# A change to a kernel

A Trainium2 kernel in raw Bass. Each change is traced through the code before it is run; then its result is given, and at the end why.

## The inputs

From the reference program:

~~~python
kernel_name = 'mk_adaln_ffn_d2_seqx_r4_9d24b6'
~~~

The reference program's inputs, by name, type and shape:

~~~text
x: float32 [128, 64, 1024]
itok_B_0_15: int32 [128]
itok_B_6_15: int32 [128]
L0_cond_weights: float32 [16, 64, 64]
L0_ffn_Wq: float32 [64, 1024]
L0_ffn_Wr: float32 [48, 64]
L0_ffn_aux_keys: float32 [256, 64]
L0_ffn_aux_values: float32 [256, 1024]
L0_ffn_Wvd: float32 [64, 1024]
L0_ffn_Wvu: float32 [1024, 64]
L0_ffn_Wu1: float32 [256, 1024]
L0_ffn_bu1: float32 [256]
L0_ffn_Wu2: float32 [1, 256]
L0_ffn_bu2: float32 [1]
L0_ffn_gate_w1: float32 []
L0_ffn_gate_bias: float32 []
L0_ffn_log_rel: float32 [256]
L1_cond_base_weight: float32 [1024, 1024]
L1_cond_base_bias: float32 [1024]
L1_cond_lora_A_w: float32 [32, 16, 1024]
L1_cond_lora_B_w: float32 [32, 1024, 16]
L1_ffn_W_base: float32 [1024, 1024]
L1_ffn_b_base: float32 [1024]
L1_ffn_enc0: float32 [32, 1024]
L1_ffn_enc1: float32 [8, 1024]
L1_ffn_coefs0: float32 [3, 1024, 32]
L1_ffn_coefs1: float32 [3, 1024, 8]
L1_ffn_mask0: bool [3, 1024, 32]
L1_ffn_mask1: bool [3, 1024, 8]
~~~

## The kernel

This version passes the check below. Parts that the changes do not touch are left out, as marked.

~~~python
from contextlib import ExitStack
import numpy as np
import concourse.bass as bass
from concourse import mybir
F32 = mybir.dt.float32
F32R = mybir.dt.float32r
I32 = mybir.dt.int32
U8 = mybir.dt.uint8
ALU = mybir.AluOpType
ACT = mybir.ActivationFunctionType
AX = mybir.AxisListType
P = 128
BATCH, CH, HID = 128, 64, 1024
NT = BATCH * CH // P
KC = HID // P
HALF = HID // 2
NCOND = 16
NLORA, RANK = 32, 16
NUNC = HID // 4
BOT = 64
RDIM = 48
NSLOT = 256
RENC = 40
NEXP = 3
GRP = RANK
NUG, NQG = NUNC // GRP, BOT // GRP
HQW = NUNC + BOT
PAW = HQW + 2 * RANK
LBLK = NLORA * RANK // P
LPB = NLORA // LBLK
NEG = -1.0e30
REPLACED = -3.0e38
VAR_A = 16
TANH_C = 0.7978845608028654
def f(ap):
    return ap.bitcast(F32)
def product3(pe, out, a_hi, a_lo, b_hi, b_lo, start, stop, skip=False):
    pe.matmul(out, a_hi, b_hi, start=start, stop=False, skip_group_check=skip)
    pe.matmul(out, a_hi, b_lo, start=False, stop=False, skip_group_check=skip)
    return pe.matmul(out, a_lo, b_hi, start=False, stop=stop, skip_group_check=skip)
def wait_apart(eng, spacer, signal, count):
# ... lines 42 to 44 left out
def known_positive(count):
    return not isinstance(count, int) or count > 0
def build(nc, t):
    with ExitStack() as top:
        def sem(name):
            return top.enter_context(nc.semaphore(name))
# ... lines 51 to 57 stand in the diff
        pair = [top.enter_context(nc.psum_tensor(f"pair{n}", [P, HID], F32)) for n in range(4)]
        g = {}
        for name, shape, dt in (
            ("ident", [P, P], F32), ("ident_r", [P, P], F32R), ("lora_mask", [2 * RANK, P], F32),
            ("ones", [P, P], F32), ("spacer", [1, 1], F32),
# ... lines 63 to 71 left out
        for name, shape, dt in (
            ("v_x", [P, 2, HID], F32), ("v_hi", [P, 2, HID], F32R), ("v_lo", [P, 2, HID], F32R),
            ("v_w", [P, 4, 2, P], F32R), ("v_stats", [P, 2, 12], F32), ("v_mv", [P, 2, 2], F32),
        ):
            v[name] = tile(vstack, name, shape, dt)
        v["x_loaded"] = [sem(f"v_x_loaded{r}") for r in range(2)]
        v["w_loaded"] = [sem(f"v_w_loaded{r}") for r in range(4)]
        for name in ("v_hi_ready", "v_lo_ready", "v_mm_done", "v_bn_done", "v_aggr_done", "v_var_ready"):
            v[name] = sem(name)
        v["psum"] = pair[0:2]
        kstack = top.enter_context(ExitStack())
        k_hi, k_lo = setup_block(nc, t, g, v, pair, sem, tile, kstack)
        m_hi = tile(top, "m_hi", [P, KC, HID], F32R, side="right")
        m_lo = tile(top, "m_lo", [P, KC, HID], F32R, side="right")
        fold_block(nc, t, g, v, pair, sem, tile, k_hi, k_lo, m_hi, m_lo)
        kstack.close()
        vstack.close()
        main_block(nc, t, g, pair, sem, tile, m_hi, m_lo)
def var_load(sp, t, g, v, n, slot):
# ... lines 91 to 101 left out
    sp.dma_start(v["v_x"][:, s, :], bass.AP(t["x"].tensor, x_off, [[HID, P], [1, HID]])
                 ).then_inc(v["x_loaded"][s], 16)
    if known_positive(used):
        sp.wait_ge(v["v_mm_done"], used)
    for b in range(2):
        src = bass.AP(t["w_kinds"].tensor, offs[b], [[4 * CH, CH], [CH, 2], [1, CH]])
        sp.dma_start(f(v["v_w"][b * CH:(b + 1) * CH, slot, :, b * CH:(b + 1) * CH]), src
                     ).then_inc(v["w_loaded"][slot], 16)
def var_hi(act, v, n, slot):
    s = slot % 2
    act.wait_ge(v["x_loaded"][s], (n - s) * 8 + 16)
    if known_positive(n - 1):
        act.wait_ge(v["v_mm_done"], n - 1)
    act.copy(v["v_hi"][:, s, :], v["v_x"][:, s, :]).then_inc(v["v_hi_ready"], 1)
def var_lo(pool, v, n, slot):
    s = slot % 2
    ready = n + 1 if isinstance(n, int) else pool.snap(n + 1)
    pool.wait_ge(v["v_hi_ready"], ready)
    pool.tensor_tensor(v["v_lo"][:, s, :], v["v_x"][:, s, :], f(v["v_hi"][:, s, :]),
                       ALU.subtract).then_inc(v["v_lo_ready"], 1)
def var_mm(pe, v, n, slot):
    s = slot % 2
    pe.wait_ge(v["v_lo_ready"], n + 1)
    pe.wait_ge(v["w_loaded"][slot], quarter_count(n, slot))
    if known_positive(n - 1):
        pe.wait_ge(v["v_bn_done"], n - 1)
    w_hi, w_lo = v["v_w"][:, slot, 0, :], v["v_w"][:, slot, 1, :]
    out = v["psum"][s]
    for h in range(2):
        c = slice(h * HALF, (h + 1) * HALF)
        last = product3(pe, out[:, c], w_hi, w_lo, v["v_hi"][:, s, c], v["v_lo"][:, s, c], True, True)
    last.then_inc(v["v_mm_done"], 1)
def quarter_count(n, slot):
    return (n - slot) * 8 + 32
def var_stats(dve, spacer, g, v, n, slot):
    s = slot % 2
    dve.wait_ge(v["v_mm_done"], n + 1)
    if known_positive(n - 1):
        dve.wait_ge(v["v_aggr_done"], n - 1)
    dve.bn_stats(v["v_stats"][:, s, 0:6], v["psum"][s][:, 0:HALF])
    dve.bn_stats(v["v_stats"][:, s, 6:12], v["psum"][s][:, HALF:HID]).then_inc(v["v_bn_done"], 1)
    if known_positive(n - 1):
        dve.wait_ge(v["v_var_ready"], n - 1)
    wait_apart(dve, spacer, v["v_bn_done"], n + 1)
# ... lines 146 to 209 stand in the diff
                    ids = [sp.value_load(g["cond_ids"][:, 2 * n + b:2 * n + b + 1], min_val=0,
                                         max_val=NCOND - 1) for b in range(2)]
                    for b in range(2):
                        off = sp.snap(ids[b] * (CH * 4 * CH))
# ... lines 214 to 351 stand in the diff
                chain = [0]
                def link(ins):
                    chain[0] += 1
                    ins.then_inc(s["s_chain"], 1)
                    dve.wait_ge(s["s_chain"], chain[0])
# ... lines 357 to 362 stand in the diff
                dve.tensor_scalar(router[:, 0:NSLOT], small[:, 0:NSLOT], float(RDIM) ** -0.5, None, ALU.mult)
                link(dve.tensor_scalar(router[:, NSLOT:], keys[:], float(BOT) ** -0.5, None, ALU.mult))
                link(dve.tensor_copy(g["router_a"][:], router[:]))
# ... lines 366 to 399 stand in the diff
        blk_raw = tile(st, "blk_raw", [P, KC, P])
        blk_hi = tile(st, "blk_hi", [P, 2, KC, P], F32R)
        blk_lo = tile(st, "blk_lo", [P, 2, KC, P], F32R)
# ... lines 403 to 407 left out
        s = {n: sem(n) for n in names}
# ... lines 409 to 411 left out
        with nc.Block() as block:
            @block.sync
            def _(sp):
# ... lines 415 to 417 left out
                def load_block(b):
                    split = b if isinstance(b, int) else sp.snap(b)
                    off = b * (P * HID) if isinstance(b, int) else sp.snap(b * (P * HID))
                    if known_positive(b):
                        sp.wait_ge(s["blo_ready"], split)
# ... lines 423 to 436 left out
            def _(act):
                def block_hi(b, i):
                    act.wait_ge(s["raw_loaded"], b * 16 + 16)
                    act.copy(blk_hi[:, i], blk_raw[:]).then_inc(s["bhi_ready"], 1)
# ... lines 441 to 457 left out
                def evac_bk(b):
                    def go(z):
                        if b:
                            act.wait_ge(s["bk_stored"], b * 32)
                        act.copy(bk_hi[:], z[:]).then_inc(s["evac_hi_ready"], 1)
                    return go
                def store(b):
                    act.wait_ge(s["banks_free"], b + 3)
                    for part, src in (("bk_hi", bk_hi), ("bk_lo", bk_lo)):
                        act.dma_start(t[part][b * P:(b + 1) * P, :], f(src[:])).then_inc(s["bk_stored"], 16)
# ... lines 468 to 480 left out
            def _(pool):
                def row_lo(b, q):
                    var_lo(pool, v, b * per + (VAR_A + q), q % per)
                def split(b, i):
                    ready = b + 1 if isinstance(b, int) else pool.snap(b + 1)
                    pool.wait_ge(s["bhi_ready"], ready)
                    pool.tensor_tensor(blk_lo[:, i], blk_raw[:], f(blk_hi[:, i]), ALU.subtract
                                       ).then_inc(s["blo_ready"], 1)
# ... lines 489 to 505 left out
            def _(pe):
# ... lines 507 to 533 left out
            def _(dve):
                spacer = g["spacer"][:]
                def one(b, i, lo, hi, beside=None):
# ... lines 537 to 541 left out
                    dve.tensor_tensor(lo, zpair[i][:], f(hi), ALU.subtract).then_inc(s["banks_free"], 1)
                def const_step(b, q):
                    n = b * per + q
                    k, src = n // 2, (k_hi, k_lo)[n % 2]
# ... lines 546 to 549 left out
                    dve.scalar_tensor_tensor(part[:], f(src[:, k, :]), bb[:, k:k + 1], part[:], ALU.mult,
                                             ALU.add).then_inc(s["c_chain"], 1)
                def m_rows(b):
                    return [m[:, bass.ds(b - LBLK, 1), :].rearrange("p a n -> p (a n)") for m in (m_lo, m_hi)]
                part = g["const_part"]
                dve.memset(part[:], 0.0).then_inc(s["part_cleared"], 1)
# ... lines 556 to 558 left out
                with dve.Fori(0, KC // 2) as j:
                    b = j * 2 + LBLK
                    one(b, 0, *m_rows(b))
                    one(b + 1, 1, *m_rows(b + 1))
def main_block(nc, t, g, pair, sem, tile, m_hi, m_lo):
    with ExitStack() as st:
# ... lines 565 to 571 stand in the diff
            ("rhs_a", [P, HID], F32R), ("rhs_b", [P, 2, HID], F32R), ("rhs_c", [P, 2, HID], F32R),
            ("bd", [P, 2, 4, P], F32R), ("wa", [P, 2, 2, 2, RANK], F32R),
            ("lhs_a", [P, P], F32R), ("lhs_b", [P, P], F32R), ("lhs_c", [P, P], F32R),
            ("query", [P, P], F32R), ("q_a", [P, P], F32R), ("q_b", [P, P], F32R),
            ("u_sb", [P, P], F32R), ("e_t", [P, 2, P], F32), ("hm", [2 * RANK, P], F32),
# ... lines 577 to 584 left out
        ):
            b[name] = tile(st, "t_" + name, shape, dt)
        def wu_raw():
# ... lines 588 to 593 stand in the diff
            first = 2 + NUG + half * (NQG // 2)
            return b["narrow"][:, first:first + NQG // 2, part].rearrange("p g k r -> p g (k r)")
        col = b["col"]
# ... lines 597 to 601 left out
        A_GROUP = (0, 2 + NUG + NQG)
# ... lines 603 to 608 left out
        loaded = {n: [sem(f"{n}_loaded{p}") for p in range(2)] for n in ("xt", "lora")}
        moved = [sem(f"out_slot_moved{p}") for p in range(2)]
        names = ("wq_in row_in gate_in const_cleared const_done const_hi_ready const_placed lvu_ready ln_ready lsum1_ready "
                 "mean_done norm_ready wu_hi_ready wu_split wq_hi_ready wq_split cleared "
                 "v_mm_ready va_ready vb_ready gates_ready m_chain "
                 "xhi_ready xlo_ready s1a_done s1b_done mixq_done qt_done score_done et_done u_done ut_done "
                 "h_done out_done pa_hi_ready pa_lo_ready pm_hi0_ready pm_hi1_ready pm_lo0_ready pm_lo1_ready "
                 "q_hi_ready q_split z_ready z2_ready arg_ready tanh_ready gelu_ready lsum_ready "
                 "ltanh_ready unc_ready clip_ready scaled_ready unorm_ready gtanh_ready gate_ready gated_ready "
# ... lines 618 to 640 stand in the diff
                                          max_val=NCOND - 1) for n in range(2)]
# ... lines 642 to 648 stand in the diff
                        sp.wait_ge(s["out_done"], used)
                    done = loaded["lora"][p]
                    for n in range(2):
# ... lines 652 to 660 stand in the diff
                                     ).then_inc(done, 16)
                        bk_h = bass.AP(t["bk_hi"].tensor, bk_off[n], [[HID, RANK], [1, HID]])
                        bk_l = bass.AP(t["bk_lo"].tensor, bk_off[n], [[HID, RANK], [1, HID]])
                        for base, dst, src in ((BOT, "rhs_b", bk_h), (BOT + 2 * RANK, "rhs_b", bk_h),
                                               (0, "rhs_c", bk_l)):
                            r0 = base + n * RANK
                            sp.dma_start(f(b[dst][r0:r0 + RANK, p, :]), src).then_inc(done, 16)
                def store(j, p):
                    off = sp.snap(j * (P * HID)) if not isinstance(j, int) else j * P * HID
# ... lines 670 to 708 left out
            def has_old(n):
                return not isinstance(n, int) or n > 0
            def arrived(n, p, each):
                return (n - p) * (each // 2) + each
# ... lines 713 to 721 stand in the diff
                split_x(0, 0)
                for p in range(2):
                    act.wait_ge(moved[p], 16)
                act.copy(wu_groups(0), wu_raw()).then_inc(s["wu_hi_ready"], 1)
                act.wait_ge(s["wq_in"], 32)
                act.copy(wq_groups(0, 0), wq_raw(0))
                act.copy(wq_groups(1, 0), wq_raw(1)).then_inc(s["wq_hi_ready"], 1)
# ... lines 729 to 735 left out
                act.copy(b["rhs_a"][:], out_ps[:]).then_inc(s["va_ready"], 1)
                act.wait_ge(s["gates_ready"], 1)
                def step(n, p):
                    if has_old(n):
                        act.wait_ge(s["s1b_done"], n)
                        act.copy(b["pm_hi"][:, 0:HALF], pm_ps[:, 0:HALF]).then_inc(s["pm_hi0_ready"], 1)
                        act.copy(b["pm_hi"][:, HALF:], pm_ps[:, HALF:]).then_inc(s["pm_hi1_ready"], 1)
                        act.wait_ge(s["ut_done"], n)
                        act.copy(b["lhs_a"][:], misc_ps[:, 0:P])
                        act.copy(b["lhs_b"][0:BOT, :], misc_ps[0:BOT, 0:P]).then_inc(s["ut_ready"], 1)
                    if has_new(n):
                        act.wait_ge(s["s1a_done"], n + 1)
                        act.copy(b["pa_hi"][:, p, :], pa_ps[:, 0:PAW]).then_inc(s["pa_hi_ready"], 1)
                    if not isinstance(n, int) or n + 1 < NT:
                        split_x(n + 1, 1 - p)
                    if has_old(n):
                        act.wait_ge(s["out_done"], n)
                        act.wait_ge(moved[1 - p], arrived(n - 1, 1 - p, 16))
                        act.copy(b["out_sb"][:, 1 - p, :], out_ps[:]).then_inc(s["out_ready"], 1)
                    if has_new(n):
                        act.wait_ge(s["qt_done"], n + 1)
                        act.copy(b["q_a"][:], misc_ps[:, 0:P])
                        act.copy(b["q_b"][0:BOT, :], misc_ps[0:BOT, 0:P]).then_inc(s["qt_ready"], 1)
# ... lines 759 to 776 left out
                        act.activation(c1(UNC), c1(LTANH), ACT.Identity, scale=1.25,
                                       bias=g["norm_var"][:, bass.ds(n, 1)]).then_inc(s["unc_ready"], 1)
# ... lines 779 to 782 left out
            @block.gpsimd
            def _(pool):
                pool.memset(f(b["bd"][:]), 0.0).then_inc(s["cleared"], 1)
# ... lines 786 to 791 stand in the diff
                def step(n, p):
                    if not isinstance(n, int) or n + 1 < NT:
                        split_x(n + 1, 1 - p)
                steps(pool, step)
            @block.tensor
            def _(pe):
# ... lines 798 to 810 left out
                def step(n, p):
                    o = 1 - p
                    if has_new(n):
                        pe.wait_ge(s["xlo_ready"], n + 1)
                        pe.wait_ge(loaded["lora"][p], arrived(n, p, LPT))
# ... lines 816 to 909 left out
            def _(dve):
                spacer = g["spacer"][:]
                chain = [0]
                def link(ins):
                    chain[0] += 1
                    ins.then_inc(s["m_chain"], 1)
                    dve.wait_ge(s["m_chain"], chain[0])
# ... lines 917 to 958 left out
                def step(n, p):
# ... lines 960 to 983 left out
                    if has_new(n):
# ... lines 985 to 998 left out
                        wait_apart(dve, spacer, s["score_done"], n + 1)
                        dve.max(b["top8"][:], score_ps[:, 0:NSLOT]).then_inc(s["top8_ready"], 1)
                        wait_apart(dve, spacer, s["top8_ready"], n + 1)
# ... lines 1002 to 1006 left out
                        wait_apart(dve, spacer, s["penalty_ready"], n + 1)
# ... lines 1008 to 1032 left out
                        dve.tensor_scalar(c1(GATE), c1(GTANH), 0.5, 0.5, ALU.mult, ALU.add).then_inc(s["gate_ready"], 1)
# ... lines 1034 to 1038 left out
                        dve.tensor_tensor(c1(SCALE), c1(GATED), c1(RSUM), ALU.mult).then_inc(s["scale_ready"], 1)
# ... lines 1040 to 1050 left out
def kernel(**inputs):
# ... lines 1052 to 1059 left out
    lora_a = a["L1_cond_lora_A_w"]
    lora_b = a["L1_cond_lora_B_w"]
    coefs = np.concatenate([a["L1_ffn_coefs0"], a["L1_ffn_coefs1"]], axis=2)
    masks = np.concatenate([a["L1_ffn_mask0"], a["L1_ffn_mask1"]], axis=2).view(np.uint8)
# ... lines 1064 to 1066 left out
    wvu = chunks(a["L0_ffn_Wvu"])
    data = {
# ... lines 1069 to 1073 left out
        "ident": np.eye(P, dtype=np.float32),
        "lora_mask": np.kron(np.eye(2), np.ones((RANK, CH))).astype(np.float32),
        "wvu": np.concatenate([wvu, wvu], axis=2),
# ... lines 1077 to 1083 stand in the diff
        "masks": np.ascontiguousarray(expert(masks)).view(np.int32),
        "enc": np.concatenate([a["L1_ffn_enc0"], a["L1_ffn_enc1"]], axis=0),
        "fourier": fourier_matrix(HID).reshape(KC, P, HID),
        "w_base_t": a["L1_ffn_W_base"].T.reshape(KC, P, HID),
# ... lines 1088 to 1101 left out
    for name, value in data.items():
        value = np.ascontiguousarray(value)
        arrays["in_" + name] = value
        aps[name] = nc.dram_tensor("in_" + name, value.shape, mybir.dt.from_np(value.dtype),
                                   kind="ExternalInput").ap()
# ... lines 1107 to 1110 left out
~~~

## The check

Each version is built for the chip and then run in the instruction-level simulator with its race detector on. The run must end, and the outputs must be finite and agree with the reference within bounds. A version can fail by a data race, a semaphore race, a deadlock, NaN or inf, wrong values, a read of memory that it has not written, or a refusal by the build. The simulator fills memory that was never written with NaN and refuses most reads of bytes that still belong to an earlier tile.

## Change 1, to the kernel above

~~~diff
--- before.py
+++ after.py
@@ -51,7 +51,6 @@
         def tile(stack, name, shape, dt=F32, side="left"):
             return stack.enter_context(nc.sbuf_tensor(name, shape, dt, side=side))
         t["w_kinds"] = nc.dram_tensor("w_kinds", (NCOND, CH, 4, CH), F32, kind="Internal").ap()
-        t["a_split"] = nc.dram_tensor("a_split", (NLORA, P, 2, KC, RANK), F32, kind="Internal").ap()
         t["wa_split"] = nc.dram_tensor("wa_split", (NLORA, P, 2, RANK), F32, kind="Internal").ap()
         t["bk_hi"] = nc.dram_tensor("bk_hi", (NLORA * RANK, HID), F32, kind="Internal").ap()
         t["bk_lo"] = nc.dram_tensor("bk_lo", (NLORA * RANK, HID), F32, kind="Internal").ap()
@@ -146,64 +145,83 @@
     dve.bn_aggr(v["v_mv"][:, s, :], v["v_stats"][:, s, :]).then_inc(v["v_aggr_done"], 1)
     dve.wait_ge(v["v_aggr_done"], n + 1)
     dve.tensor_copy(g["var"][:, bass.ds(n, 1)], v["v_mv"][:, s, 1:2]).then_inc(v["v_var_ready"], 1)
+BESIDE = {1: ("K", 1), 2: ("K", 2), 3: ("K", 3), 4: ("WA", 0), 5: ("K", 4), 6: ("K", 5), 7: ("WA", 1),
+          8: ("K", 6), 9: ("K", 7), 10: ("WA", 2), 11: ("VD", 0), 12: ("WA", 3)}
 def setup_block(nc, t, g, v, pair, sem, tile, kstack):
-    with ExitStack() as right, ExitStack() as early:
-        fourier = tile(right, "fourier", [P, KC, HID], F32, "right")
-        kf = tile(right, "kf", [P, KC, HID], F32, "right")
-        enc_hi = tile(right, "enc_hi", [RENC, HID], F32R, "right")
-        enc_lo = tile(right, "enc_lo", [RENC, HID], F32R, "right")
-        cs_hi = tile(right, "cs_hi", [RENC, HID], F32R, "right")
-        cs_lo = tile(right, "cs_lo", [RENC, HID], F32R, "right")
-        enc = tile(early, "enc", [RENC, HID])
-        w_raw = tile(early, "w_raw", [CH, NCOND, CH])
-        w_plus = tile(early, "w_plus", [CH, NCOND, CH])
-        w_kinds = tile(early, "w_kinds_sb", [CH, NCOND, 4, CH], F32R)
-        coefs = tile(early, "coefs", [P, NEXP, KC * RENC])
-        masks = tile(early, "masks", [P, NEXP, KC * RENC // 4], I32)
-        av_t = tile(early, "av_t", [P, KC, NSLOT])
-        wvd_t = tile(early, "wvd_t", [P, KC, BOT])
-        wvu = tile(early, "wvu", [P, KC, P])
-        a_raw = tile(early, "a_raw", [P, LPB, KC, RANK])
-        a_split = tile(early, "a_split_sb", [P, LPB, 2, KC, RANK], F32R)
-        wa_split = tile(early, "wa_split_sb", [P, NLORA, 2, RANK], F32R)
-        wr = tile(early, "wr", [RDIM, 2 * BOT])
-        wtw = tile(early, "wtw", [BOT, 2 * BOT])
-        keys = tile(early, "keys", [P, NSLOT])
-        router = tile(early, "router", [P, 2 * NSLOT])
-        logrel = tile(early, "logrel", [1, 2 * NSLOT])
-        logrel_hi = tile(early, "logrel_hi", [1, 2 * NSLOT], F32R)
-        logrel_lo = tile(early, "logrel_lo", [1, 2 * NSLOT], F32R)
-        early.close()
+    with ExitStack() as early:
+        with ExitStack() as passing:
+            fourier = tile(passing, "fourier", [P, KC, HID])
+            kf = tile(passing, "kf", [P, KC, HID])
         k_hi = tile(kstack, "k_hi", [P, KC, HID], F32R)
         k_lo = tile(kstack, "k_lo", [P, KC, HID], F32R)
-        names = ("ids_in w_in enc_in coefs_in av_in a_in wvu_in keys_in logrel_in fourier_in wbase_in "
-                 "w_stored a_stored wa_stored logrel_placed s_chain zeroed w_plus_ready w_hi_ready w_kinds_ready "
+        def small_tile(name, shape, dt=F32):
+            return tile(early, name, shape, dt, "right")
+        enc = small_tile("enc", [RENC, HID])
+        enc_hi = small_tile("enc_hi", [RENC, HID], F32R)
+        enc_lo = small_tile("enc_lo", [RENC, HID], F32R)
+        cs_hi = small_tile("cs_hi", [RENC, HID], F32R)
+        cs_lo = small_tile("cs_lo", [RENC, HID], F32R)
+        w_raw = small_tile("w_raw", [CH, NCOND, CH])
+        w_plus = small_tile("w_plus", [CH, NCOND, CH])
+        w_kinds = small_tile("w_kinds_sb", [CH, NCOND, 4, CH], F32R)
+        coefs = small_tile("coefs", [P, NEXP, KC * RENC])
+        masks = small_tile("masks", [P, NEXP, KC * RENC // 4], I32)
+        av_t = small_tile("av_t", [P, KC, NSLOT])
+        wvd_t = small_tile("wvd_t", [P, KC, BOT])
+        wvu = small_tile("wvu", [P, KC, P])
+        a_raw = small_tile("a_raw", [P, LPB, KC, RANK])
+        a_hi = small_tile("a_hi", [P, LPB, KC, RANK], F32R)
+        a_lo = small_tile("a_lo", [P, LPB, KC, RANK], F32R)
+        wa_split = small_tile("wa_split_sb", [P, NLORA, 2, RANK], F32R)
+        wr = small_tile("wr", [RDIM, 2 * BOT])
+        wtw = small_tile("wtw", [BOT, 2 * BOT])
+        keys = small_tile("keys", [P, NSLOT])
+        router = small_tile("router", [P, 2 * NSLOT])
+        logrel = small_tile("logrel", [1, 2 * NSLOT])
+        logrel_hi = small_tile("logrel_hi", [1, 2 * NSLOT], F32R)
+        logrel_lo = small_tile("logrel_lo", [1, 2 * NSLOT], F32R)
+        names = ("ids_in w_in enc_in coefs_in av_in a_in wvu_in wr_in keys_in logrel_in "
+                 "w_stored wa_stored logrel_placed s_chain zeroed w_plus_ready w_hi_ready w_kinds_ready "
                  "enc_hi_ready enc_split wvu_hi_ready wvu_split wsum_ready a_hi_ready a_split_ready "
                  "wa_mm_done wa_split_ready vd_mm_done vd_ready wtw_mm_done wtw_ready g_mm_done "
                  "router_ready cs_mm_done cs_hi_ready cs_split k_mm_done k_sum_ready k_hi_ready "
-                 "logrel_split").split()
+                 "k_lo_left_ready k_lo_right_ready logrel_split").split()
         s = {n: sem(n) for n in names}
+        fourier_in = [sem(f"fourier_in{k}") for k in range(KC // 2)]
+        wbase_in = [sem(f"wbase_in{k}") for k in range(KC // 2)]
+        k_ps = pair[2]
         small = pair[3][:, 0:HALF]
         wa_bank = pair[3][:, HALF:HID]
-        kpair = pair[2:4]
+        LEFT, RIGHT = slice(0, HALF), slice(HALF, HID)
         with nc.Block() as block:
             @block.sync
             def _(sp):
                 sp.dma_start(w_raw[:], t["cond_w"]).then_inc(s["w_in"], 16)
                 sp.dma_start(g["ident"][:], t["ident"]).then_inc(s["w_in"], 16)
+                sp.dma_start(coefs[:], t["coefs"]).then_inc(s["coefs_in"], 16)
+                sp.dma_start(masks[:], t["masks"]).then_inc(s["coefs_in"], 16)
+                def load_two(dst, src, k, done):
+                    sp.dma_start(dst[:, 2 * k:2 * k + 2, :], t[src][2 * k:2 * k + 2].rearrange("k p n -> p k n")
+                                 ).then_inc(done[k], 16)
+                for k in range(KC // 2):
+                    load_two(fourier, "fourier", k, fourier_in)
                 for name in ("cond_ids", "lora_ids"):
                     sp.dma_start(g[name][:], t[name]).then_inc(s["ids_in"], 16)
-                sp.dma_start(v["v_x"][:, 0, :], bass.AP(t["x"].tensor, 0, [[HID, P], [1, HID]])
-                             ).then_inc(v["x_loaded"][0], 16)
-                sp.dma_start(v["v_x"][:, 1, :], bass.AP(t["x"].tensor, P * HID, [[HID, P], [1, HID]])
-                             ).then_inc(v["x_loaded"][1], 16)
-                sp.wait_ge(s["w_kinds_ready"], 1)
+                for n in range(2):
+                    sp.dma_start(v["v_x"][:, n, :], bass.AP(t["x"].tensor, n * P * HID, [[HID, P], [1, HID]])
+                                 ).then_inc(v["x_loaded"][n], 16)
+                sp.wait_ge(s["w_kinds_ready"], 2)
                 sp.dma_start(t["w_kinds"].rearrange("n c k d -> c n k d"), f(w_kinds[:])
                              ).then_inc(s["w_stored"], 16)
+                for k in range(KC // 4):
+                    load_two(kf, "w_base_t", k, wbase_in)
                 sp.wait_ge(s["ids_in"], 32)
                 sp.wait_ge(s["w_stored"], 16)
                 sp.wait_ge(s["zeroed"], 1)
                 for n in range(VAR_A):
+                    if n == 2:
+                        for k in range(KC // 4, KC // 2):
+                            load_two(kf, "w_base_t", k, wbase_in)
                     if n >= 2:
                         var_load(sp, t, g, v, n, n % 4)
                         continue
@@ -214,138 +232,124 @@
                         src = bass.AP(t["w_kinds"].tensor, off, [[4 * CH, CH], [CH, 2], [1, CH]])
                         sp.dma_start(f(v["v_w"][b * CH:(b + 1) * CH, n, :, b * CH:(b + 1) * CH]), src
                                      ).then_inc(v["w_loaded"][n], 16)
+                sp.wait_ge(s["wa_split_ready"], 1)
+                sp.dma_start(t["wa_split"].rearrange("l p s r -> p l s r"), f(wa_split[:])
+                             ).then_inc(s["wa_stored"], 16)
+                sp.wait_ge(s["wa_stored"], 16)
             @block.scalar
             def _(act):
-                for dst, src in ((wvu[:], t["wvu"]), (wr[:], t["wr"]), (g["lora_mask"][:], t["lora_mask"])):
-                    act.dma_start(dst, src).then_inc(s["wvu_in"], 16)
+                def load_a(c):
+                    act.dma_start(a_raw[:], t["lora_a"][c * LPB:(c + 1) * LPB].rearrange("l p (k r) -> p l k r", r=RANK)
+                                  ).then_inc(s["a_in"], 16)
+                act.dma_start(wr[:], t["wr"]).then_inc(s["wr_in"], 16)
                 act.dma_start(keys[:], t["keys_t"]).then_inc(s["keys_in"], 16)
                 act.dma_start(logrel[:], t["log_rel"]).then_inc(s["logrel_in"], 16)
-                act.dma_start(a_raw[:], t["lora_a"][0]).then_inc(s["a_in"], 16)
-                act.dma_start(av_t[:], t["av_t"]).then_inc(s["av_in"], 16)
-                act.dma_start(wvd_t[:], t["wvd_t"]).then_inc(s["av_in"], 16)
-                act.dma_start(coefs[:], t["coefs"]).then_inc(s["coefs_in"], 16)
-                act.dma_start(masks[:], t["masks"]).then_inc(s["coefs_in"], 16)
                 act.dma_start(enc[:], t["enc"]).then_inc(s["enc_in"], 16)
-                for k in range(KC):
-                    act.dma_start(fourier[:, k, :], t["fourier"][k]).then_inc(s["fourier_in"], 16)
-                for k in range(KC):
-                    act.dma_start(kf[:, k, :], t["w_base_t"][k]).then_inc(s["wbase_in"], 16)
+                act.dma_start(g["lora_mask"][:], t["lora_mask"]).then_inc(s["wr_in"], 16)
                 act.wait_ge(s["w_in"], 32)
-                act.copy(w_kinds[:, :, 0, :], w_raw[:])
+                act.copy(w_kinds[:, :, 0, :], w_raw[:]).then_inc(s["w_hi_ready"], 1)
                 act.wait_ge(s["w_plus_ready"], 1)
                 act.copy(w_kinds[:, :, 2, :], w_plus[:]).then_inc(s["w_hi_ready"], 1)
-                act.wait_ge(s["wvu_in"], 48)
-                act.copy(g["wvu_hi"][:], wvu[:]).then_inc(s["wvu_hi_ready"], 1)
-                for c in range(LBLK):
-                    act.wait_ge(s["a_in"], 16 * (c + 1))
-                    if c:
-                        act.wait_ge(s["wa_mm_done"], c)
-                        act.wait_ge(s["a_stored"], 16 * c)
-                    act.copy(a_split[:, :, 0], a_raw[:]).then_inc(s["a_hi_ready"], 1)
-                    if c + 1 < LBLK:
-                        act.wait_ge(s["a_split_ready"], c + 1)
-                        act.dma_start(a_raw[:], t["lora_a"][c + 1]).then_inc(s["a_in"], 16)
-                    var_hi(act, v, 2 * c, (2 * c) % 4)
-                    var_hi(act, v, 2 * c + 1, (2 * c + 1) % 4)
                 act.wait_ge(s["enc_in"], 16)
                 act.copy(enc_hi[:], enc[:]).then_inc(s["enc_hi_ready"], 1)
                 act.wait_ge(s["cs_mm_done"], 1)
-                act.mul(cs_hi[:], pair[2][0:RENC, :], 0.5).then_inc(s["cs_hi_ready"], 1)
-                act.wait_ge(s["w_stored"], 16)
-                act.wait_ge(s["a_stored"], 16 * LBLK)
-                act.wait_ge(s["wa_stored"], 16)
-                act.wait_ge(s["logrel_placed"], 32)
-                for k in range(KC):
-                    var_hi(act, v, 8 + k, k % 4)
+                act.mul(cs_hi[:], k_ps[0:RENC, :], 0.5).then_inc(s["cs_hi_ready"], 1)
+                act.dma_start(wvu[:], t["wvu"]).then_inc(s["wvu_in"], 16)
+                load_a(0)
+                act.dma_start(av_t[:], t["av_t"]).then_inc(s["av_in"], 16)
+                act.dma_start(wvd_t[:], t["wvd_t"]).then_inc(s["av_in"], 16)
+                def k_high(k):
                     act.wait_ge(s["k_sum_ready"], k + 1)
                     act.copy(k_hi[:, k, :], kf[:, k, :]).then_inc(s["k_hi_ready"], 1)
+                def a_high(c):
+                    if c == 0:
+                        act.wait_ge(s["wvu_in"], 16)
+                        act.copy(g["wvu_hi"][:], wvu[:]).then_inc(s["wvu_hi_ready"], 1)
+                    else:
+                        act.wait_ge(s["wa_mm_done"], c)
+                    act.wait_ge(s["a_in"], 16 * (c + 1))
+                    act.copy(a_hi[:], a_raw[:]).then_inc(s["a_hi_ready"], 1)
+                k_high(0)
+                for n in range(VAR_A):
+                    work, i = BESIDE.get(n, (None, 0))
+                    if work == "WA":
+                        a_high(i)
+                    var_hi(act, v, n, n % 4)
+                    if work == "K":
+                        k_high(i)
+                    if work == "WA" and i + 1 < LBLK:
+                        act.wait_ge(s["a_split_ready"], i + 1)
+                        load_a(i + 1)
             @block.gpsimd
             def _(pool):
                 pool.memset(g["ones"][:], 1.0)
                 pool.memset(f(g["router_b"][:]), 0.0)
                 pool.memset(f(v["v_w"][:]), 0.0).then_inc(s["zeroed"], 1)
-                pool.wait_ge(s["w_hi_ready"], 1)
-                pool.tensor_tensor(w_kinds[:, :, 1, :], w_raw[:], f(w_kinds[:, :, 0, :]), ALU.subtract)
-                pool.tensor_tensor(w_kinds[:, :, 3, :], w_plus[:], f(w_kinds[:, :, 2, :]),
-                                   ALU.subtract).then_inc(s["w_kinds_ready"], 1)
-                pool.wait_ge(s["wvu_hi_ready"], 1)
-                pool.tensor_tensor(g["wvu_lo"][:], wvu[:], f(g["wvu_hi"][:]),
-                                   ALU.subtract).then_inc(s["wvu_split"], 1)
-                for c in range(LBLK):
-                    pool.wait_ge(s["a_hi_ready"], c + 1)
-                    pool.tensor_tensor(a_split[:, :, 1], a_raw[:], f(a_split[:, :, 0]),
-                                       ALU.subtract).then_inc(s["a_split_ready"], 1)
-                    pool.wait_ge(s["a_split_ready"], c + 1)
-                    pool.dma_start(t["a_split"][c * LPB:(c + 1) * LPB].rearrange("l p s k r -> p l s k r"),
-                                   f(a_split[:])).then_inc(s["a_stored"], 16)
-                    var_lo(pool, v, 2 * c, (2 * c) % 4)
-                    var_lo(pool, v, 2 * c + 1, (2 * c + 1) % 4)
-                pool.wait_ge(s["enc_hi_ready"], 1)
-                pool.tensor_tensor(enc_lo[:], enc[:], f(enc_hi[:]), ALU.subtract).then_inc(s["enc_split"], 1)
-                pool.wait_ge(s["wa_split_ready"], 1)
-                pool.dma_start(t["wa_split"].rearrange("l p s r -> p l s r"), f(wa_split[:])
-                               ).then_inc(s["wa_stored"], 16)
                 pool.wait_ge(s["logrel_split"], 1)
                 pool.wait_ge(s["router_ready"], 1)
                 pool.dma_start(f(g["router_b"][BOT:BOT + 1, :]), f(logrel_hi[:])).then_inc(s["logrel_placed"], 16)
                 pool.dma_start(f(g["router_b"][BOT + 1:BOT + 2, :]), f(logrel_lo[:])).then_inc(s["logrel_placed"], 16)
+                def k_low(k):
+                    pool.wait_ge(s["k_hi_ready"], k + 1)
+                    pool.tensor_tensor(k_lo[:, k, RIGHT], kf[:, k, RIGHT], f(k_hi[:, k, RIGHT]), ALU.subtract
+                                       ).then_inc(s["k_lo_right_ready"], 1)
+                k_low(0)
+                for n in range(VAR_A):
+                    work, i = BESIDE.get(n, (None, 0))
+                    var_lo(pool, v, n, n % 4)
+                    if work == "K":
+                        k_low(i)
                 pool.wait_ge(s["logrel_placed"], 32)
-                pool.wait_ge(s["wa_stored"], 16)
-                pool.wait_ge(s["a_stored"], 16 * LBLK)
-                for k in range(KC):
-                    var_lo(pool, v, 8 + k, k % 4)
-                    pool.wait_ge(s["k_hi_ready"], k + 1)
-                    pool.tensor_tensor(k_lo[:, k, :], kf[:, k, :], f(k_hi[:, k, :]), ALU.subtract)
                 pool.drain()
             @block.tensor
             def _(pe):
-                pe.wait_ge(s["wvu_in"], 48)
+                pe.wait_ge(s["wsum_ready"], 1)
+                for k in range(KC):
+                    pe.wait_ge(fourier_in[k // 2], 16)
+                    for c in (LEFT, RIGHT):
+                        last = pe.matmul(k_ps[0:RENC, c], coefs[:, 0, k * RENC:(k + 1) * RENC], fourier[:, k, c],
+                                         start=(k == 0), stop=(k == KC - 1))
+                last.then_inc(s["cs_mm_done"], 1)
+                pe.wait_ge(s["wr_in"], 32)
                 pe.matmul(small[0:BOT, 0:2 * BOT], wr[:, 0:BOT], wr[:], start=True, stop=True
                           ).then_inc(s["wtw_mm_done"], 1)
                 pe.wait_ge(s["keys_in"], 16)
                 pe.wait_ge(s["wtw_ready"], 1)
                 pe.matmul(small[:, 0:NSLOT], wtw[:], keys[0:BOT, :], start=True, stop=True
                           ).then_inc(s["g_mm_done"], 1)
-                for c in range(LBLK):
+                def k_chunk(k):
+                    if k:
+                        pe.wait_ge(s["k_sum_ready"], k)
+                    else:
+                        pe.wait_ge(s["enc_split"], 1)
+                        pe.wait_ge(s["cs_split"], 1)
+                    e = slice(k * P, (k + 1) * P)
+                    for c in (LEFT, RIGHT):
+                        last = product3(pe, k_ps[:, c], enc_hi[:, e], enc_lo[:, e], cs_hi[:, c], cs_lo[:, c],
+                                        True, True)
+                    last.then_inc(s["k_mm_done"], 1)
+                def wa_block(c):
                     pe.wait_ge(s["wvu_split"], 1)
                     pe.wait_ge(s["a_split_ready"], c + 1)
                     for k in range(KC):
                         last = product3(pe, wa_bank[:, c * P:(c + 1) * P],
                                         g["wvu_hi"][:, k, :], g["wvu_lo"][:, k, :],
-                                        a_split[:, :, 0, k, :], a_split[:, :, 1, k, :], k == 0, k == KC - 1)
+                                        a_hi[:, :, k, :], a_lo[:, :, k, :], k == 0, k == KC - 1)
                     last.then_inc(s["wa_mm_done"], 1)
-                    var_mm(pe, v, 2 * c, (2 * c) % 4)
-                    var_mm(pe, v, 2 * c + 1, (2 * c + 1) % 4)
-                pe.wait_ge(s["av_in"], 32)
-                pe.wait_ge(s["router_ready"], 1)
-                for b in range(2):
-                    for k in range(KC):
-                        last = pe.matmul(small[:, b * BOT:(b + 1) * BOT], av_t[:, k, b * P:(b + 1) * P],
-                                         wvd_t[:, k, :], start=(k == 0), stop=(k == KC - 1))
-                last.then_inc(s["vd_mm_done"], 1)
-                pe.wait_ge(s["wsum_ready"], 1)
-                pe.wait_ge(s["fourier_in"], 16 * KC)
-                for h in range(2):
-                    for k in range(KC):
-                        last = pe.matmul(pair[2][0:RENC, h * HALF:(h + 1) * HALF],
-                                         coefs[:, 0, k * RENC:(k + 1) * RENC],
-                                         fourier[:, k, h * HALF:(h + 1) * HALF],
-                                         start=(k == 0), stop=(k == KC - 1))
-                last.then_inc(s["cs_mm_done"], 1)
-                pe.wait_ge(s["cs_split"], 1)
-                pe.wait_ge(s["enc_split"], 1)
-                pe.wait_ge(s["vd_ready"], 1)
-                pe.wait_ge(s["wa_split_ready"], 1)
-                for k in range(KC):
-                    if k >= 2:
-                        pe.wait_ge(s["k_sum_ready"], k - 1)
-                    for h in range(2):
-                        c = slice(h * HALF, (h + 1) * HALF)
-                        e = slice(k * P, (k + 1) * P)
-                        last = product3(pe, kpair[k % 2][:, c], enc_hi[:, e], enc_lo[:, e],
-                                        cs_hi[:, c], cs_lo[:, c], True, True)
-                    last.then_inc(s["k_mm_done"], 1)
-                    var_mm(pe, v, 8 + k, k % 4)
+                def value_operand(_):
+                    pe.wait_ge(s["av_in"], 32)
+                    pe.wait_ge(s["router_ready"], 1)
+                    for b in range(2):
+                        for k in range(KC):
+                            last = pe.matmul(small[:, b * BOT:(b + 1) * BOT], av_t[:, k, b * P:(b + 1) * P],
+                                             wvd_t[:, k, :], start=(k == 0), stop=(k == KC - 1))
+                    last.then_inc(s["vd_mm_done"], 1)
+                k_chunk(0)
+                for n in range(VAR_A):
+                    if n in BESIDE:
+                        work, i = BESIDE[n]
+                        {"K": k_chunk, "WA": wa_block, "VD": value_operand}[work](i)
+                    var_mm(pe, v, n, n % 4)
             @block.vector
             def _(dve):
                 spacer = g["spacer"][:]
@@ -357,6 +361,26 @@
                 dve.wait_ge(s["w_in"], 32)
                 id_b = g["ident"][0:CH, 0:CH].unsqueeze(1).broadcast_to([CH, NCOND, CH])
                 dve.tensor_tensor(w_plus[:], w_raw[:], id_b, ALU.add).then_inc(s["w_plus_ready"], 1)
+                dve.wait_ge(s["coefs_in"], 32)
+                link(dve.tensor_tensor(coefs[:], coefs[:], masks[:].bitcast(U8), ALU.mult))
+                link(dve.tensor_tensor(coefs[:, 0, :], coefs[:, 0, :], coefs[:, 1, :], ALU.add))
+                dve.tensor_tensor(coefs[:, 0, :], coefs[:, 0, :], coefs[:, 2, :], ALU.add
+                                  ).then_inc(s["wsum_ready"], 1)
+                dve.wait_ge(s["w_hi_ready"], 1)
+                dve.tensor_tensor(w_kinds[:, :, 1, :], w_raw[:], f(w_kinds[:, :, 0, :]), ALU.subtract
+                                  ).then_inc(s["w_kinds_ready"], 1)
+                dve.wait_ge(s["w_hi_ready"], 2)
+                dve.tensor_tensor(w_kinds[:, :, 3, :], w_plus[:], f(w_kinds[:, :, 2, :]), ALU.subtract
+                                  ).then_inc(s["w_kinds_ready"], 1)
+                dve.wait_ge(s["enc_hi_ready"], 1)
+                dve.tensor_tensor(enc_lo[:], enc[:], f(enc_hi[:]), ALU.subtract).then_inc(s["enc_split"], 1)
+                dve.wait_ge(s["logrel_in"], 16)
+                link(dve.tensor_copy(logrel_hi[:], logrel[:]))
+                dve.tensor_tensor(logrel_lo[:], logrel[:], f(logrel_hi[:]), ALU.subtract
+                                  ).then_inc(s["logrel_split"], 1)
+                dve.wait_ge(s["cs_hi_ready"], 1)
+                dve.scalar_tensor_tensor(cs_lo[:], k_ps[0:RENC, :], 0.5, f(cs_hi[:]), ALU.mult,
+                                         ALU.subtract).then_inc(s["cs_split"], 1)
                 dve.wait_ge(s["wtw_mm_done"], 1)
                 dve.tensor_copy(wtw[:], small[0:BOT, 0:2 * BOT]).then_inc(s["wtw_ready"], 1)
                 dve.wait_ge(s["g_mm_done"], 1)
@@ -366,34 +390,41 @@
                 dve.wait_ge(s["zeroed"], 1)
                 dve.tensor_tensor(g["router_b"][0:BOT, :], router[0:BOT, :], f(g["router_a"][0:BOT, :]),
                                   ALU.subtract).then_inc(s["router_ready"], 1)
-                dve.wait_ge(s["logrel_in"], 16)
-                link(dve.tensor_copy(logrel_hi[:], logrel[:]))
-                dve.tensor_tensor(logrel_lo[:], logrel[:], f(logrel_hi[:]), ALU.subtract
-                                  ).then_inc(s["logrel_split"], 1)
-                dve.wait_ge(s["coefs_in"], 32)
-                link(dve.tensor_tensor(coefs[:], coefs[:], masks[:].bitcast(U8), ALU.mult))
-                link(dve.tensor_tensor(coefs[:, 0, :], coefs[:, 0, :], coefs[:, 1, :], ALU.add))
-                dve.tensor_tensor(coefs[:, 0, :], coefs[:, 0, :], coefs[:, 2, :], ALU.add
-                                  ).then_inc(s["wsum_ready"], 1)
-                for n in range(2 * LBLK):
+                def k_sum(k):
+                    dve.wait_ge(wbase_in[k // 2], 16)
+                    dve.wait_ge(s["k_mm_done"], k + 1)
+                    dve.tensor_tensor(kf[:, k, :], kf[:, k, :], k_ps[:, :], ALU.add).then_inc(s["k_sum_ready"], 1)
+                def k_low(k):
+                    dve.wait_ge(s["k_hi_ready"], k + 1)
+                    dve.tensor_tensor(k_lo[:, k, LEFT], kf[:, k, LEFT], f(k_hi[:, k, LEFT]), ALU.subtract
+                                      ).then_inc(s["k_lo_left_ready"], 1)
+                def a_low(c):
+                    if c == 0:
+                        dve.wait_ge(s["wvu_hi_ready"], 1)
+                        dve.tensor_tensor(g["wvu_lo"][:], wvu[:], f(g["wvu_hi"][:]), ALU.subtract
+                                          ).then_inc(s["wvu_split"], 1)
+                    dve.wait_ge(s["a_hi_ready"], c + 1)
+                    dve.tensor_tensor(a_lo[:], a_raw[:], f(a_hi[:]), ALU.subtract).then_inc(s["a_split_ready"], 1)
+                k_sum(0)
+                for n in range(VAR_A):
+                    work, i = BESIDE.get(n, (None, 0))
+                    if work == "K":
+                        k_sum(i)
+                        k_low(i - 1)
+                    if work == "WA":
+                        a_low(i)
                     var_stats(dve, spacer, g, v, n, n % 4)
-                dve.wait_ge(s["wa_mm_done"], LBLK)
-                wa3 = wa_bank.rearrange("p (l r) -> p l r", r=RANK)
-                link(dve.tensor_copy(wa_split[:, :, 0, :], wa3))
-                dve.tensor_tensor(wa_split[:, :, 1, :], wa3, f(wa_split[:, :, 0, :]), ALU.subtract
-                                  ).then_inc(s["wa_split_ready"], 1)
-                dve.wait_ge(s["vd_mm_done"], 1)
-                dve.tensor_copy(g["vd"][:], small[:, 0:2 * BOT].rearrange("p (b v) -> p b v", b=2)
-                                ).then_inc(s["vd_ready"], 1)
-                dve.wait_ge(s["cs_hi_ready"], 1)
-                dve.scalar_tensor_tensor(cs_lo[:], pair[2][0:RENC, :], 0.5, f(cs_hi[:]), ALU.mult,
-                                         ALU.subtract).then_inc(s["cs_split"], 1)
-                dve.wait_ge(s["wbase_in"], 16 * KC)
-                for k in range(KC):
-                    dve.wait_ge(s["k_mm_done"], k + 1)
-                    dve.tensor_tensor(kf[:, k, :], kf[:, k, :], kpair[k % 2][:, :], ALU.add
-                                      ).then_inc(s["k_sum_ready"], 1)
-                    var_stats(dve, spacer, g, v, 8 + k, k % 4)
+                    if work == "VD":
+                        dve.wait_ge(s["vd_mm_done"], 1)
+                        dve.tensor_copy(g["vd"][:], small[:, 0:2 * BOT].rearrange("p (b v) -> p b v", b=2)
+                                        ).then_inc(s["vd_ready"], 1)
+                    if work == "WA" and i == LBLK - 1:
+                        dve.wait_ge(s["wa_mm_done"], LBLK)
+                        wa3 = wa_bank.rearrange("p (l r) -> p l r", r=RANK)
+                        link(dve.tensor_copy(wa_split[:, :, 0, :], wa3))
+                        dve.tensor_tensor(wa_split[:, :, 1, :], wa3, f(wa_split[:, :, 0, :]), ALU.subtract
+                                          ).then_inc(s["wa_split_ready"], 1)
+                k_low(KC - 1)
     return k_hi, k_lo
 def fold_block(nc, t, g, v, pair, sem, tile, k_hi, k_lo, m_hi, m_lo):
     with ExitStack() as st:
@@ -565,7 +596,7 @@
         b = {}
         for name, shape, dt in (
             ("narrow", [P, 2 + NUG + NQG + 2, 2, KC, GRP], F32R),
-            ("xt", [P, 2, HID], F32), ("xt_hi", [P, 2, HID], F32R), ("xt_lo", [P, 2, HID], F32R),
+            ("a_raw", [P, 2, 2, KC * GRP], F32), ("xt", [P, 2, HID], F32), ("xt_hi", [P, 2, HID], F32R), ("xt_lo", [P, 2, HID], F32R),
             ("pm_hi", [P, HID], F32R), ("pm_lo", [P, HID], F32R),
             ("pa_hi", [P, 2, PAW], F32R), ("pa_lo", [P, 2, PAW], F32R),
             ("out_sb", [P, 2, HID], F32),
@@ -588,6 +619,8 @@
             return b["out_sb"][:].rearrange("p a (g c) -> p (a g) c", c=KC * GRP)
         def wq_raw(half):
             return b[("probs", "logits")[half]][:].rearrange("p (g c) -> p g c", c=KC * GRP)
+        def lora_groups(p, part):
+            return b["narrow"][:, A_GROUP[p]:A_GROUP[p] + 2, part].rearrange("p g k r -> p g (k r)")
         def wu_groups(part):
             return b["narrow"][:, 2:2 + NUG, part].rearrange("p g k r -> p g (k r)")
         def wq_groups(half, part):
@@ -618,23 +651,30 @@
                  "qt_ready top8_ready rest_ready penalty_ready logits_ready negmax_ready exp_ready rsum_ready "
                  "scale_ready et_ready uhi_ready u_split ut_ready hm_ready hhi_ready h_ready out_ready").split()
         s = {n: sem("m_" + n) for n in names}
-        LPT = 16 * 12
+        XPT = 16 * 3
+        LPT = 16 * 10
         with nc.Block() as block:
             @block.sync
             def _(sp):
-                sp.dma_start(b["xt"][:, 0, :], bass.AP(t["x_t"].tensor, 0, [[HID, P], [1, HID]])
-                             ).then_inc(loaded["xt"][0], 16)
+                def load_x(i, p):
+                    off = sp.snap(i * (P * HID)) if not isinstance(i, int) else i * P * HID
+                    split = sp.snap(i - 1) if not isinstance(i, int) else i - 1
+                    lora = [sp.value_load(g["lora_ids"][:, bass.ds(i * 2 + n, 1)], min_val=0,
+                                          max_val=NLORA - 1) for n in range(2)]
+                    a_off = [sp.snap(c * (P * KC * RANK)) for c in lora]
+                    if known_positive(split):
+                        sp.wait_ge(s["xlo_ready"], split)
+                    sp.dma_start(b["xt"][:, p, :], bass.AP(t["x_t"].tensor, off, [[HID, P], [1, HID]])
+                                 ).then_inc(loaded["xt"][p], 16)
+                    for n in range(2):
+                        sp.dma_start(b["a_raw"][:, p, n, :],
+                                     bass.AP(t["lora_a"].tensor, a_off[n], [[KC * RANK, P], [1, KC * RANK]])
+                                     ).then_inc(loaded["xt"][p], 16)
+                load_x(0, 0)
                 for p in range(2):
                     sp.dma_start(b["out_sb"][:, p, :], t["wu1_t"][:, p, :]).then_inc(moved[p], 16)
                 sp.dma_start(b["probs"][:], t["wq_t"][:, 0:NSLOT]).then_inc(s["wq_in"], 16)
                 sp.dma_start(b["logits"][:], t["wq_t"][:, NSLOT:]).then_inc(s["wq_in"], 16)
-                def load_x(i, p):
-                    off = sp.snap(i * (P * HID)) if not isinstance(i, int) else i * P * HID
-                    split = sp.snap(i - 1) if not isinstance(i, int) else i - 1
-                    if known_positive(split):
-                        sp.wait_ge(s["xlo_ready"], split)
-                    sp.dma_start(b["xt"][:, p, :], bass.AP(t["x_t"].tensor, off, [[HID, P], [1, HID]])
-                                 ).then_inc(loaded["xt"][p], 16)
                 def load_picked(i, p):
                     used = sp.snap(i - 1) if not isinstance(i, int) else i - 1
                     cond = [sp.value_load(g["cond_ids"][:, bass.ds(i * 2 + n, 1)], min_val=0,
@@ -642,7 +682,6 @@
                     lora = [sp.value_load(g["lora_ids"][:, bass.ds(i * 2 + n, 1)], min_val=0,
                                           max_val=NLORA - 1) for n in range(2)]
                     w_off = [sp.snap(c * (CH * 4 * CH)) for c in cond]
-                    a_off = [sp.snap(c * (P * 2 * KC * RANK)) for c in lora]
                     wa_off = [sp.snap(c * (P * 2 * RANK)) for c in lora]
                     bk_off = [sp.snap(c * (RANK * HID)) for c in lora]
                     if known_positive(used):
@@ -652,9 +691,6 @@
                         rows = slice(n * CH, (n + 1) * CH)
                         sp.dma_start(f(b["bd"][rows, p, :, rows]),
                                      bass.AP(t["w_kinds"].tensor, w_off[n], [[4 * CH, CH], [CH, 4], [1, CH]])
-                                     ).then_inc(done, 16)
-                        sp.dma_start(f(b["narrow"][:, A_GROUP[p] + n]),
-                                     bass.AP(t["a_split"].tensor, a_off[n], [[2 * KC * RANK, P], [1, 2 * KC * RANK]])
                                      ).then_inc(done, 16)
                         sp.dma_start(f(b["wa"][:, p, :, n, :]),
                                      bass.AP(t["wa_split"].tensor, wa_off[n], [[2 * RANK, P], [RANK, 2], [1, RANK]])
@@ -713,9 +749,10 @@
             @block.scalar
             def _(act):
                 def split_x(i, p):
-                    act.wait_ge(loaded["xt"][p], arrived(i, p, 16))
+                    act.wait_ge(loaded["xt"][p], arrived(i, p, XPT))
                     if known_positive(i - 1):
                         act.wait_ge(s["s1b_done"], i - 1)
+                    act.copy(lora_groups(p, 0), b["a_raw"][:, p])
                     act.copy(b["xt_hi"][:, p, :], b["xt"][:, p, :]).then_inc(s["xhi_ready"], 1)
                 act.wait_ge(s["lvu_ready"], 1)
                 act.activation(b["lv_ln"][:], b["lv_u"][:], ACT.Ln).then_inc(s["ln_ready"], 1)
@@ -786,6 +823,7 @@
                 def split_x(i, p):
                     ready = i + 1 if isinstance(i, int) else pool.snap(i + 1)
                     pool.wait_ge(s["xhi_ready"], ready)
+                    pool.tensor_tensor(lora_groups(p, 1), b["a_raw"][:, p], f(lora_groups(p, 0)), ALU.subtract)
                     pool.tensor_tensor(b["xt_lo"][:, p, :], b["xt"][:, p, :], f(b["xt_hi"][:, p, :]),
                                        ALU.subtract).then_inc(s["xlo_ready"], 1)
                 split_x(0, 0)
@@ -1077,7 +1115,7 @@
         "wr": np.concatenate([a["L0_ffn_Wr"]] * 2, axis=1),
         "keys_t": np.concatenate([a["L0_ffn_aux_keys"].T] * 2, axis=0),
         "log_rel": np.concatenate([a["L0_ffn_log_rel"]] * 2).reshape(1, 2 * NSLOT),
-        "lora_a": lora_a.reshape(LBLK, LPB, RANK, KC, P).transpose(0, 4, 1, 3, 2),
+        "lora_a": lora_a.reshape(NLORA, RANK, KC, P).transpose(0, 3, 2, 1).reshape(NLORA, P, KC * RANK),
         "av_t": chunks(a["L0_ffn_aux_values"].T),
         "wvd_t": chunks(a["L0_ffn_Wvd"].T),
         "coefs": expert(coefs),
~~~

### Trace

1. Hunks in order.
 - DRAM `a_split` is dropped.
 - `BESIDE` interleaves K, WA and VD work with the 16 variance trips. `fourier`/`kf` go in a stack closed before `k_hi`/`k_lo`, and the small tiles move to the right side. `k_ps = pair[2]` replaces `kpair`.
 - DMA queues, `fourier_in`/`wbase_in` and the other counts change. `w_kinds`, `enc`, `wvu` and `a` lows move to Vector, and `k_lo` is split LEFT (Vector) / RIGHT (GpSimd).
 - Main: `a_raw` tile, `XPT = 48`, `LPT = 160`, `lora_groups` split by Scalar and GpSimd.
 - Host: `lora_a` becomes [NLORA, P, 128].

2. Space in setup, in bytes per partition. Before: the early tiles sum to 74432, four enc/cs tiles make 16384, `fourier`+`kf` make 65536, total 156352, with k under the early tiles. After: right side 74432 + 16384 = 90816 (`a_hi`+`a_lo` equal the old `a_split`), plus left 65536, again 156352. The peak does not move. Main grows by `a_raw`, 2·2·128·4 = 2048; its total cannot be formed.

3. Does the overlay clobber live data? With the same start and shapes, `k_hi` is on `fourier` and `k_lo` on `kf`. The first `k_hi` write waits `k_sum_ready` 1, which follows `k_mm_done` 1, then `cs_split`, `cs_hi_ready` and `cs_mm_done`; all reads of `fourier` are over. `k_lo[:, k, LEFT]` is an exact in-place subtract over `kf[:, k, LEFT]`, and both halves wait `k_hi_ready` k+1, after Scalar has read the row. `kf` rows 4..7 load at n == 2, into rows nothing has yet touched through `k_lo`. Row k+1 sums touch other bytes than row k.

4. PSUM. The Fourier product interleaves LEFT and RIGHT of `k_ps`: columns 0..511 and 512..1023, 2 KiB each, two banks, so each `start=(k == 0)` clears only its own. `k_chunk(0)` waits `cs_split`, after both Scalar and Vector have read. `k_chunk(k)` waits `k_sum_ready` k, the read of chunk k-1. `small` and `wa_bank` are different banks of `pair[3]`; `value_operand` waits `router_ready`, after Vector's read of `small`. The final `wa_bank` read waits `wa_mm_done` 4. No bank is shared by two engines at once.

5. Does the prologue deadlock? Vector gives `w_plus_ready` and `wsum_ready` from loads alone. Scalar copies w, waits `w_plus_ready`, copies enc, then waits `cs_mm_done`; TensorE needs only `wsum_ready` and the four `fourier_in`. Vector meanwhile needs `w_hi_ready` 1, 2 and `enc_hi_ready`, all issued by Scalar before that wait. Then `cs_hi_ready`, `cs_split`, wtw, g, router follow. TensorE's `wr_in` 32 is wr plus lora_mask. SP stores w after `w_kinds_ready` 2 and loads `wbase_in[0]`, so `k_sum(0)` can run. GpSimd waits `logrel_split` and `router_ready`, neither needing it beyond `zeroed`, given earlier.

6. Trips. n=0: TensorE var_mm(0) follows var_hi/var_lo(0); Scalar's `k_high(0)` needs `k_sum_ready` 1. n=1: TensorE `k_chunk(1)` needs `k_sum_ready` 1; Vector `k_sum(1)`, `k_low(0)`; Scalar var_hi(1), `k_high(1)` needing 2. n=4: Scalar gives `wvu_hi_ready` and `a_hi_ready` 1, Vector `a_low(0)` gives `a_split_ready` 1, TensorE `wa_block(0)`; Scalar then does var_hi(4) before waiting `a_split_ready` 1, so nothing is circular. n=7: `wa_mm_done` 1 exists from n=4. n=12: `wa_block(3)` precedes var_mm(12), and Vector takes `wa_mm_done` 4 after stats(12). K indices 1..7 occur once each; `k_low` on Vector runs 0..6 and then 7. All waits are reachable.

7. Reuse in WA: `a_hi` is rewritten after `wa_mm_done` c; `a_lo` follows through `a_hi_ready`; `load_a(i + 1)` follows `a_split_ready` i+1, after both readers of `a_raw`. `a_in` has one DMA in flight per count, as `fourier_in`/`wbase_in` each have one DMA; multi-DMA counts are awaited in full.

8. Same-engine reads on Vector: w_plus into `w_kinds[:, :, 3, :]` is ordered through `w_plus_ready`, Scalar and `w_hi_ready` 2. `kf` from `k_sum` to `k_low` goes through `k_hi_ready`. Coefs and logrel use `link`. Closed.

9. Block end: who waits for the last `k_low(KC - 1)` on Vector? No printed line waits `k_lo_left_ready`, while GpSimd has `pool.drain()`. `vd_ready` also lost its waiter, though SP's `wa_split_ready` comes later in Vector's order. Whether leaving `nc.Block()` waits for completion is not printed, and the Trainium skill does not say. In the fold, Vector's last act is `one(b + 1, 1, ...)` writing `m_lo` with nothing printed after it, which shows a similar handover but proves nothing alone. It remains the open risk. Pending DMAs are covered: `w_stored`, `wa_stored`, `logrel_placed` are all awaited.

10. Main counts. `load_x` issues 1 + 2 DMAs, 48 = XPT; `arrived(2, 0, 48)` = 96, right for the second use of slot 0. `load_picked` now issues per n: bd, wa, three bk = 5, times 2 = 10, matching LPT.

11. Main reuse. `a_raw[:, p]` is refilled after `xlo_ready` i-1, that is, tile i-2 split by GpSimd and before that Scalar. Groups `A_GROUP[p]` are rewritten after `s1b_done` i-1, the same guard as `xt_hi`. The other parity uses groups 22..23 instead of 0..1, so the write for tile n+1 is disjoint. TensorE's readers wait `xlo_ready` n+1, on the second GpSimd instruction; every core finishes its share of the first before the second, so the lora low part is in. The TensorE reader lines are left out.

12. Layout. Host transpose gives [l, p, k, r]; `load_a` views it as p l k r, and main reads 128 contiguous elements at c·P·KC·RANK. `lora_groups` is [P, 2, 128], matching `a_raw[:, p]`, in the old k, r order. SBUF-only operands on GpSimd are legal.

13. Weighing: counts, aliases and engine orders close. The riskiest new access is in-place `k_lo` over `kf`, closed by `dve.wait_ge(s["k_hi_ready"], k + 1)` and its GpSimd twin. The remaining doubt is the handover at step 9, a possible race only. The forecast is a pass.

Verdict before the run: it passes the check (chance of passing: 77 in 100).

### Result

The version passed the check.

## Why change 1 passed

A near version failed with a semaphore race:

~~~text
SemaphoreRace: PE (I-735) waits for semaphore $122 fourier_in >= 16, which can be met by SP (I-56) (incremented it to 16) and also by SP (I-63) (incremented it to 128): on hardware the wait may pass after either.
~~~

From that version to this one:

~~~diff
--- before.py
+++ after.py
@@ -181,5 +181,5 @@
         logrel_hi = small_tile("logrel_hi", [1, 2 * NSLOT], F32R)
         logrel_lo = small_tile("logrel_lo", [1, 2 * NSLOT], F32R)
-        names = ("ids_in w_in enc_in coefs_in av_in a_in wvu_in wr_in keys_in logrel_in fourier_in wbase_in "
+        names = ("ids_in w_in enc_in coefs_in av_in a_in wvu_in wr_in keys_in logrel_in "
                  "w_stored wa_stored logrel_placed s_chain zeroed w_plus_ready w_hi_ready w_kinds_ready "
                  "enc_hi_ready enc_split wvu_hi_ready wvu_split wsum_ready a_hi_ready a_split_ready "
@@ -188,4 +188,6 @@
                  "k_lo_left_ready k_lo_right_ready logrel_split").split()
         s = {n: sem(n) for n in names}
+        fourier_in = [sem(f"fourier_in{k}") for k in range(KC // 2)]
+        wbase_in = [sem(f"wbase_in{k}") for k in range(KC // 2)]
         k_ps = pair[2]
         small = pair[3][:, 0:HALF]
@@ -199,6 +201,9 @@
                 sp.dma_start(coefs[:], t["coefs"]).then_inc(s["coefs_in"], 16)
                 sp.dma_start(masks[:], t["masks"]).then_inc(s["coefs_in"], 16)
-                for k in range(KC):
-                    sp.dma_start(fourier[:, k, :], t["fourier"][k]).then_inc(s["fourier_in"], 16)
+                def load_two(dst, src, k, done):
+                    sp.dma_start(dst[:, 2 * k:2 * k + 2, :], t[src][2 * k:2 * k + 2].rearrange("k p n -> p k n")
+                                 ).then_inc(done[k], 16)
+                for k in range(KC // 2):
+                    load_two(fourier, "fourier", k, fourier_in)
                 for name in ("cond_ids", "lora_ids"):
                     sp.dma_start(g[name][:], t[name]).then_inc(s["ids_in"], 16)
@@ -209,6 +214,6 @@
                 sp.dma_start(t["w_kinds"].rearrange("n c k d -> c n k d"), f(w_kinds[:])
                              ).then_inc(s["w_stored"], 16)
-                for k in range(KC // 2):
-                    sp.dma_start(kf[:, k, :], t["w_base_t"][k]).then_inc(s["wbase_in"], 16)
+                for k in range(KC // 4):
+                    load_two(kf, "w_base_t", k, wbase_in)
                 sp.wait_ge(s["ids_in"], 32)
                 sp.wait_ge(s["w_stored"], 16)
@@ -216,6 +221,6 @@
                 for n in range(VAR_A):
                     if n == 2:
-                        for k in range(KC // 2, KC):
-                            sp.dma_start(kf[:, k, :], t["w_base_t"][k]).then_inc(s["wbase_in"], 16)
+                        for k in range(KC // 4, KC // 2):
+                            load_two(kf, "w_base_t", k, wbase_in)
                     if n >= 2:
                         var_load(sp, t, g, v, n, n % 4)
@@ -301,5 +306,5 @@
                 pe.wait_ge(s["wsum_ready"], 1)
                 for k in range(KC):
-                    pe.wait_ge(s["fourier_in"], 16 * (k + 1))
+                    pe.wait_ge(fourier_in[k // 2], 16)
                     for c in (LEFT, RIGHT):
                         last = pe.matmul(k_ps[0:RENC, c], coefs[:, 0, k * RENC:(k + 1) * RENC], fourier[:, k, c],
@@ -387,5 +392,5 @@
                                   ALU.subtract).then_inc(s["router_ready"], 1)
                 def k_sum(k):
-                    dve.wait_ge(s["wbase_in"], 16 * (k + 1))
+                    dve.wait_ge(wbase_in[k // 2], 16)
                     dve.wait_ge(s["k_mm_done"], k + 1)
                     dve.tensor_tensor(kf[:, k, :], kf[:, k, :], k_ps[:, :], ALU.add).then_inc(s["k_sum_ready"], 1)
~~~

The place where it could most easily have broken is the chunked loading that lets TensorE start the Fourier product early. The near version put all `KC` = 8 loads on one semaphore and waited `pe.wait_ge(s["fourier_in"], 16 * (k + 1))`. Its message names that wait: `fourier_in >= 16` can be met by I-56, which took the count to 16, or by I-63, which took it to 128. Eight increments of 16 make 128, so these are likely the first and last loads.

The rule is in the message and in the Trainium skill's DMA page: a DMA's increment of 16 is made of separate engine completions, the engines finish independently, and a partial count on a semaphore that two DMAs in flight share does not say which DMA landed; it asks for one semaphore per in-flight slot.

Here `fourier_in = [sem(f"fourier_in{k}") for k in range(KC // 2)]` gives four semaphores, each fed by one `load_two` that moves two rows, and `pe.wait_ge(fourier_in[k // 2], 16)` is the full count of exactly that DMA. `wbase_in[k // 2]` does the same for `k_sum`. The kernel before the change also shared one `fourier_in`, but protected it with `pe.wait_ge(s["fourier_in"], 16 * KC)`, the full total, which no subset of loads can meet.

The trace in hindsight. The forecast was right. Step 7 decided it, briefly: "`fourier_in`/`wbase_in` each have one DMA" matches `load_two`, one increment of 16 per semaphore. The recounts hold: 74432 + 16384 = 90816, 48 for `XPT`, 96 for the second use of slot 0, 160 for `LPT`. Step 13 ranks the `k_lo` over `kf` alias as riskiest and does not mention the shared-semaphore hazard that the near version hit. Step 9's doubt about the last `k_low` at block end is settled for the simulator only; the chip was not run. Step 11 rests partly on left-out TensorE reader lines.

To carry over. When a change replaces one wait for the total of several DMAs by waits for partial counts, check that every increment of the semaphore that a partial count leaves out is ordered after that wait or after the increments that it counts.
